# A change to a kernel

A Trainium2 kernel in raw Bass. Each change is traced through the code before it is run; then its result is given, and at the end why.

## The inputs

From the reference program:

~~~python
kernel_name = 'mk_conv_attn_hybrid_d2_conv_nchw512_r4_bd6749'
~~~

The reference program's inputs, by name, type and shape:

~~~text
x: float32 [8, 128, 56, 56]
L0_conv_qkv_w: float32 [384, 128]
L0_conv_rpb: float32 [16, 13, 13]
L0_conv_proj_w: float32 [128, 128]
L0_conv_proj_b: float32 [128]
L1_attn_Wq: float32 [128, 128]
L1_attn_bq: float32 [128]
L1_attn_Wk: float32 [128, 128]
L1_attn_bk: float32 [128]
L1_attn_Wv: float32 [128, 128]
L1_attn_bv: float32 [128]
L1_attn_Wo: float32 [128, 128]
L1_attn_bo: float32 [128]
L1_ffn_qidx: int32 [128, 128]
L1_ffn_scales: float32 [1024]
L1_ffn_W: float32 [128, 128]
~~~

## The kernel

This version passes the check below. Parts that the changes do not touch are left out, as marked.

~~~python
from contextlib import ExitStack
import numpy as np
import concourse.bass as bass
from concourse import mybir
F32 = mybir.dt.float32
BF16 = mybir.dt.bfloat16
I32 = mybir.dt.int32
ALU = mybir.AluOpType
ACT = mybir.ActivationFunctionType
AX = mybir.AxisListType
P = 128
SIDE = 56
TOK = SIDE * SIDE
BLK = 448
NBLK = TOK // BLK
KSZ = 7
NHEADS = 16
NDIM = P // NHEADS
QI, QJ = 2, 4
WI, WJ = QI + KSZ - 1, QJ + KSZ - 1
KEYS = WI * WJ
UNITS = SIDE // QJ
STRIPS = SIDE // QI
PADJ = KSZ // 2
WIDE = SIDE + 2 * PADJ
VROW = SIDE * 2
MASKED = -1.0e30
ROW_TYPES = [0, 1, 2, STRIPS - 2, STRIPS - 1]
S_BANK = [5, 5, 4]
KPAD = 96
PRIMED = 8
TURN_BANKS = [3, 4, 5, 7]
AHEADS = 8
ADIM = P // AHEADS
GH = 4
GROUPS = AHEADS // GH
CHUNKS = -(-TOK // P)
LAST = TOK - (CHUNKS - 1) * P
Q_PARTS = [0, 1, 2, 0, 1, 0]
K_PARTS = [0, 0, 0, 1, 1, 2]
ROWS = len(Q_PARTS) * ADIM
ROWSM = ROWS + 3
AUNITS = GROUPS * NBLK
QCH = 4
QN = BLK // QCH
MAXES = QCH * GH * NBLK
SPREAD_AT, INVERT_AT, PROJECT_AT, UPDATE_AT, TAIL_DONE = 0, 1, 3, 4, 5
MAX_CHUNKS = 23
def max_steps(c):
    return range(-(-MAXES * min(c, MAX_CHUNKS) // MAX_CHUNKS), -(-MAXES * min(c + 1, MAX_CHUNKS) // MAX_CHUNKS))
def max_banks(beside):
    last, steps = {}, []
    for m in range(MAXES):
        if not beside:
            bank = [0, 1, 2, 3, 4][m % 5]
        elif m in range(max_steps(TAIL_DONE).start):
            bank = [4, 5][m % 2]
        else:
            bank = [7, 4, 5][(m - max_steps(TAIL_DONE).start) % 3]
        steps.append((bank, last.get(bank)))
        last[bank] = m
    return steps
def max_step(m):
    return m // (GH * NBLK), m // NBLK % GH, m % NBLK
OWN = 7
NF4 = [-1.0, -0.6961928009986877, -0.5250730514526367, -0.39491748809814453, -0.28444138169288635,
       -0.18477343022823334, -0.09105003625154495, 0.0, 0.07958029955625534, 0.16093020141124725,
       0.24611230194568634, 0.33791524171829224, 0.44070982933044434, 0.5626170039176941,
       0.7229568362236023, 1.0]
NF4_BLOCK = 16
def shape_constants():
    c = np.zeros((P, 4 * P + GH + 3), np.float32)
    p = np.arange(P)
    c[:, 0:P] = np.eye(P)
    c[:, P:2 * P] = 1.0 / P
    c[:, 2 * P:3 * P] = (p[:, None] // 4 == p[None, :] // 4) / 4.0
    c[:, 3 * P:4 * P] = p[:, None] == 32 * (p[None, :] // 32) + ADIM
    c[:, 4 * P:4 * P + GH] = (p[:, None] % 32) // NDIM == np.arange(GH)[None, :]
    c[:, 4 * P + GH] = 1e-5
    c[:, 4 * P + GH + 1] = 1.0
    return c
def window_row(strip):
    return min(max(QI * strip - KSZ // 2, 0), SIDE - WI)
def first_key(i):
    return min(max(i - KSZ // 2, 0), SIDE - KSZ)
def hybrid_block(nc, images, x, consts, qkv_wT, rpb, proj_wT, proj_b, Wq, bq, Wk, bk, Wv, bv, Wo, bo,
                 qidx, scales, WT, out):
    vT_dram = nc.dram_tensor("vT_padded", (SIDE * WIDE, P), F32, kind="Internal").ap()
    with ExitStack() as ctx:
        def sb(name, shape, dt=F32):
            return ctx.enter_context(nc.sbuf_tensor(name, shape, dt))
        def sem(name):
            return ctx.enter_context(nc.semaphore(name))
        X = sb("X", [P, TOK])
        C = sb("C", [P, consts.shape[1]])
# ... lines 96 to 101 left out
        W_q, W_k, W_v = sb("W_q", [P, P]), sb("W_k", [P, P]), sb("W_v", [P, P])
        W_o = sb("W_o", [P, GROUPS, P])
        W_ffn = sb("W_ffn", [P, P])
        bias_cols = sb("bias_cols", [P, 4])
        bv_rows = sb("bv_rows", [P, P])
        nat_bias = sb("nat_bias", [P, len(ROW_TYPES), 3, KEYS])
        KP = sb("KP", [P, GROUPS, GH, TOK], BF16)
        stats = sb("stats", [P, NBLK, 6])
        gn = sb("gn", [P, 12])
        block_max = sb("block_max", [P, GH * QCH, NBLK])
        row_max = sb("row_max", [P, GH * QCH])
        shift = sb("shift", [GH * QCH, 2, QN])
# ... lines 114 to 117 left out
        arena = sb("arena", [P, 32192])
        def part(at, n, dt=F32):
            v = arena[:, at:at + n]
            return v if dt == F32 else v.bitcast(dt)
        QP = part(0, GROUPS * GH * TOK // 2, BF16).rearrange("p (g t) -> p g t", g=GROUPS)
        q_parts = part(12800, 4704, BF16).rearrange("p (n t) -> p n t", n=3)
        k_parts = part(17504, 4704, BF16).rearrange("p (n t) -> p n t", n=3)
        VA = part(22208, 6400).rearrange("p (c h e) -> p c h e", c=CHUNKS, h=AHEADS)
        PB = part(28608, 3584).rearrange("p (s h t) -> p s h t", s=2, h=GH)
        XN = part(28608, TOK)
        SD, SQ = part(0, TOK), part(12800, TOK)
# ... lines 129 to 133 left out
        QB = part(10192, 2 * UNITS * 32).rearrange("p (s u e) -> p s u e", s=2, u=UNITS)
        KS = part(11088, 2 * WI * WIDE).rearrange("p (s n) -> p s n", s=2)
        SC = part(12080, 2 * UNITS * KEYS).rearrange("p (s u k) -> p s u k", s=2, u=UNITS)
        PT = part(14320, 2 * UNITS * P).rearrange("p (s u e) -> p s u e", s=2, u=UNITS)
        VP = part(17904, 2 * UNITS * P).rearrange("p (s u e) -> p s u e", s=2, u=UNITS)
        SUMS = part(21488, 64).rearrange("p (a s n) -> p a s n", a=2, s=2)
        PVM = part(23280, BLK)
        NM = part(23728, 32).rearrange("p (s n) -> p s n", s=2)
        On = part(23760, TOK)
        W_up, codes = part(1000, P), part(1200, P, I32)
        PS = ctx.enter_context(nc.psum_tensor("PS", [P, 8, 512], F32))
# ... lines 145 to 167 left out
        v_ones = sem("v_ones")
        parts_in = [sem("parts_in0"), sem("parts_in1")]
        max_scores, max_read = sem("max_scores"), sem("max_read")
        max_turned, shift_split, shift_in = sem("max_turned"), sem("shift_split"), sem("shift_in")
        sums_log, sums_inverse = sem("sums_log"), sem("sums_inverse")
        shift_negated = sem("shift_negated")
        row_max_in, shift_chain = sem("row_max_in"), sem("shift_chain")
        st_ready, exp_done, pv_done = sem("st_ready"), sem("exp_done"), sem("pv_done")
        attn_read, sums_spread, attn_normed, attn_proj, x_updated = (
# ... lines 177 to 179 left out
        reader = {GN: "dve", NQ: "act", NK: "dve", NV: "act", PROJ: "dve", M2: "dve", V2: "act", AQ: "act",
                  AK: "act", AV: "dve", M3: "dve", V3: "act", FFN: "dve"}
        count = {s: 2 if s == GN else NBLK for s in reader}
        ready_base = {s: sum(count[t] for t in range(s)) for s in reader}
        READY = sum(count.values())
        count[GN] = 1
        freed_base = {s: sum(count[t] for t in range(s) if reader[t] == reader[s]) for s in reader}
        FREED = {e: sum(count[t] for t in reader if reader[t] == e) for e in ("dve", "act")}
        freed = {"dve": freed_dve, "act": freed_act}
        def wait_block(eng, b, stage, j):
            eng.wait_ge(block_ready, b * READY + (ready_base[stage] + j + 1))
        def wait_freed(eng, b, stage, j):
            eng.wait_ge(freed[reader[stage]], b * FREED[reader[stage]] + (freed_base[stage] + j + 1))
        def apart(eng):
            eng.sem_inc(paced, 1)
        def blk(t, j):
            return t[:, j * BLK:(j + 1) * BLK]
        def unit_index(b, unit):
            g, i, d = unit
            return b * AUNITS + (i + (g * NBLK + d))
        def columns(unit):
            g, i, d = unit
            start = i * BLK + d * BLK
            return slice(start, start + BLK) if isinstance(i, int) else bass.ds(start, BLK)
        def unit_queries(unit, h, at=0, n=BLK):
            g, i, d = unit
            start = i * (GH * BLK) + ((d * GH + h) * BLK + at)
            return slice(start, start + n) if isinstance(i, int) else bass.ds(start, n)
        def attention_units(eng, body):
            for g in range(GROUPS):
                body((g, 0, 0), (g, 0, 1), (g - 1, NBLK - 1, 0) if g else None)
                with eng.Fori(1, NBLK - 1) as i:
                    body((g, i, 0), (g, i, 1), (g, i, -1))
                body((g, NBLK - 1, 0), (g + 1, 0, 0) if g + 1 < GROUPS else None, (g, NBLK - 1, -1))
        LAST_UNIT = (GROUPS - 1, NBLK - 1, 0)
        block = ctx.enter_context(nc.Block())
        @block.sync
        def _(sp):
            for s in (biased, turned_read, out_strip, pv_in, exp_done, attn_read, x_updated, pv_done):
                sp.sem_inc(s, PRIMED)
            sp.sem_inc(shift_in, 16 * PRIMED)
            def load(dst, src):
                sp.dma_start(dst, src).then_inc(weights_in, 16)
            load(C[:, :], consts)
            load(W_qkv[:, :], qkv_wT)
            load(W_proj[:, :], proj_wT)
# ... lines 226 to 234 left out
            sp.wait_ge(setup_dve, 1)
            for g in range(GROUPS):
                for j in range(GH):
                    h = g * GH + j
# ... lines 239 to 241 left out
            for t, j0 in enumerate((0, QJ, SIDE - QJ)):
                for qi in range(QI):
                    for qj in range(QJ):
                        j = j0 + qj
                        at = first_key(j) - (j0 - PADJ)
                        rx = first_key(j) - j + KSZ - 1
                        q = qi * QJ + qj
                        sp.dma_start(stage1[q:P:QI * QJ, t, :, at:at + KSZ],
                                     rpb[:, :, rx:rx + KSZ]).then_inc(table_cols_in, 16)
            sp.wait_ge(table_cols_in, 16 * 3 * QI * QJ)
            for r, s in enumerate(ROW_TYPES):
                for q in range(QI * QJ):
                    i = QI * s + q // QJ
                    at = first_key(i) - window_row(s)
                    ry = first_key(i) - i + KSZ - 1
                    sp.dma_start(nat_bias[q:P:QI * QJ, r, :, at * WJ:(at + KSZ) * WJ],
                                 stage1[q:P:QI * QJ, :, ry:ry + KSZ, :].rearrange("p t r k -> p t (r k)")
                                 ).then_inc(table_rows_in, 16)
# ... lines 260 to 263 left out
            sp.wait_ge(vpad_out, 32)
            sp.wait_ge(table_rows_in, 16 * len(ROW_TYPES) * QI * QJ)
            xv = x.rearrange("b c y x -> b c (y x)")
            yv = out.rearrange("b c y x -> b c (y x)")
            def load_values(row, k):
                for ky in range(WI):
                    src = bass.AP(tensor=vT_dram.tensor, offset=(row + ky) * (WIDE * P),
                                  ap=[[P, WJ], [QJ * P, UNITS], [1, P]])
                    sp.dma_start(VP[ky * WJ:(ky + 1) * WJ, k, :, :], src).then_inc(values_in[k], 16)
            with sp.Fori(0, images) as b:
# ... lines 274 to 295 left out
                for g in range(GROUPS):
                    for h in range(GH):
                        c0 = (g * GH + h) * ADIM
                        for n in range(len(Q_PARTS)):
                            sp.dma_start(QP[n * ADIM:(n + 1) * ADIM, g, :].rearrange(
                                             "p (i h t) -> p i h t", h=GH, t=BLK)[:, :, h, :],
                                         q_parts[c0:c0 + ADIM, Q_PARTS[n], :]).then_inc(parts_in[g], 16)
                            sp.dma_start(KP[n * ADIM:(n + 1) * ADIM, g, h, :],
                                         k_parts[c0:c0 + ADIM, K_PARTS[n], :]).then_inc(parts_in[g], 16)
                def send_shift(g, i):
                    unit = (g, i, 0)
                    for n in range(3):
                        sp.wait_ge(shift_split, unit_index(b, unit) * 3 + (n + 1))
                        sp.dma_start(QP[ROWS + n:ROWS + n + 1, g, unit_queries(unit, 0, n=GH * BLK)]
                                     .rearrange("p (o t) -> p o t", t=QN), shift_parts[:, n, :]
                                     ).then_inc(shift_in, 16)
# ... lines 312 to 321 left out
        def _(pool):
# ... lines 323 to 325 left out
            with pool.Fori(0, images) as b:
# ... lines 327 to 333 left out
                def spread_queries(tok0, k):
                    for i in range(QI):
                        src = Qn[:, bass.ds(tok0 + i * SIDE, SIDE)] if not isinstance(tok0, int) else \
                            Qn[:, tok0 + i * SIDE:tok0 + (i + 1) * SIDE]
                        dst = QB[:, k, :, :].rearrange("p u (h i j) -> p u h i j", h=GH, i=QI)[:, :, :, i, :]
                        src = src.rearrange("p (u o j) -> p u o j", o=1, j=QJ).to_broadcast([P, UNITS, GH, QJ])
                        m = head_mask.rearrange("p (o h a) -> p o h a", o=1, a=1).to_broadcast([P, UNITS, GH, QJ])
                        nc.gpsimd.tensor_tensor(dst, src, m, ALU.mult).then_inc(queries_strip, 1)
                def subtract_max(n, k):
                    pool.wait_ge(biased, (n + 1) * 6 + PRIMED)
                    m = NM[:, k, 0:UNITS].rearrange("p (u o) -> p u o", o=1).to_broadcast([P, UNITS, KEYS])
                    nc.gpsimd.tensor_tensor(SC[:, k, :, :], SC[:, k, :, :], m, ALU.add).then_inc(shifted, 1)
                def normalise(n, k):
                    pool.wait_ge(summed, n * 2 + 2)
                    r = SUMS[:, 1, k, 0:UNITS].rearrange("p (u o) -> p u o", o=1).to_broadcast([P, UNITS, KEYS])
                    nc.gpsimd.tensor_tensor(SC[:, k, :, :], SC[:, k, :, :], r, ALU.mult).then_inc(normalised, 1)
# ... lines 350 to 352 left out
                def queries(s, k):
                    if not (isinstance(s, int) and s < 2):
                        pool.wait_ge(scores_in, base + (s - 1))
                    spread_queries(s * (QI * SIDE), k)
                queries(0, 0)
                queries(1, 1)
                with pool.Fori(0, STRIPS // 2 - 1) as t:
                    for k in range(2):
                        subtract_max(base + (t * 2 + k), k)
# ... lines 362 to 369 left out
                def own(ins):
                    ins.then_inc(k_chain, 1)
                    chain[0] += 1
                    pool.wait_ge(k_chain, b * 3 + chain[0])
                    apart(pool)
# ... lines 375 to 377 left out
                nc.gpsimd.tensor_tensor(k_parts[:, 2, :], k_rest, k_parts[:, 1, :],
                                        ALU.subtract).then_inc(k_split, 1)
                nc.gpsimd.memset(VA[:, 0:CHUNKS - 1, :, ADIM:32], 1.0).then_inc(v_ones, 1)
                nc.gpsimd.memset(VA[0:LAST, CHUNKS - 1, :, ADIM:32], 1.0).then_inc(v_ones, 1)
                pool.wait_ge(v_ones, b * 3 + 2)
                apart(pool)
                nc.gpsimd.memset(VA[LAST:P, CHUNKS - 1, :, :], 0.0).then_inc(v_ones, 1)
                pool.wait_ge(v_ones, b * 3 + 3)
                apart(pool)
                def split_shift(unit):
                    u = unit_index(b, unit)
                    pool.wait_ge(shift_negated, u + 1)
                    apart(pool)
                    nc.gpsimd.tensor_copy(shift_parts[:, 0, :], shift[:, 0, :]).then_inc(shift_split, 1)
                    pool.wait_ge(shift_split, u * 3 + 1)
                    nc.gpsimd.tensor_tensor(shift[:, 1, :], shift[:, 0, :], shift_parts[:, 0, :],
                                            ALU.subtract).then_inc(shift_chain, 1)
                    pool.wait_ge(shift_chain, u + 1)
                    apart(pool)
                    nc.gpsimd.tensor_copy(shift_parts[:, 1, :], shift[:, 1, :]).then_inc(shift_split, 1)
                    pool.wait_ge(shift_split, u * 3 + 2)
                    nc.gpsimd.tensor_tensor(shift_parts[:, 2, :], shift[:, 1, :], shift_parts[:, 1, :],
                                            ALU.subtract).then_inc(shift_split, 1)
                def normalise_unit(unit):
                    pool.wait_ge(sums_inverse, unit_index(b, unit) + 1)
                    nc.gpsimd.tensor_tensor(normed[:, :], tail[:, 0, :], tail[:, 1, :], ALU.mult).then_inc(attn_normed, 1)
                def attention_unit(unit, after, before):
                    if before is not None:
                        normalise_unit(before)
                    if after is not None:
                        split_shift(after)
                split_shift((0, 0, 0))
                attention_units(pool, attention_unit)
                normalise_unit(LAST_UNIT)
                wait_freed(pool, b, FFN, NBLK - 1)
        @block.tensor
        def _(pe):
            mm = nc.tensor.matmul
            pe.wait_ge(setup_dve, len(NF4) + 2)
            pe.wait_ge(weights_in, 16 * 22)
            pe.wait_ge(setup_pool, 1)
            mm(PS[:, 0, 0:P], normed[:, 0:P], W_up, start=True, stop=True).then_inc(setup_pe, 1)
            pe.wait_ge(setup_dve, len(NF4) + 3)
            with pe.Fori(0, images) as b:
                for n in range(2):
                    pe.wait_ge(gn_cols, b * 3 + (n + 1))
                    mm(PS[:, 7, n:n + 1], group_w, gn[:, 3 * n:3 * n + 1], start=True,
                       stop=True).then_inc(block_ready, 1)
                pe.wait_ge(gn_cols, b * 3 + 3)
                for j in range(NBLK):
                    mm(PS[:, j, 0:BLK], W_qkv[:, 0:P], blk(XN, j), start=True, stop=True).then_inc(block_ready, 1)
                for j in range(NBLK):
                    wait_freed(pe, b, NQ, j)
                    mm(PS[:, j, 0:BLK], W_qkv[:, P:2 * P], blk(XN, j), start=True, stop=True).then_inc(block_ready, 1)
                for j in range(NBLK):
                    wait_freed(pe, b, NK, j)
                    for c in range(4):
                        t0 = (4 * j + c) * VROW
                        m = mm(PS[0:VROW, j, c * P:(c + 1) * P], XN[:, t0:t0 + VROW], W_qkv[:, 2 * P:3 * P],
                               start=True, stop=True)
                    m.then_inc(block_ready, 1)
                wait_freed(pe, b, NV, NBLK - 1)
                pe.wait_ge(pads_zero, b * 3 + 3)
                base = b * STRIPS
                s_at = [(0, u) if u < 5 else (1, u - 5) if u < 10 else (2, u - 10) for u in range(UNITS)]
                def scores(n, k):
                    pe.wait_ge(keys_strip, n + 1)
# ... lines 445 to 448 left out
                    for u in range(UNITS):
                        bk_, at = s_at[u]
                        for g in range(4):
                            r = slice(32 * g, 32 * g + 32)
                            m = mm(PS[r, bk_, at * KEYS:(at + 1) * KEYS], QB[r, k, u, :],
                                   win[r, :, u * QJ:u * QJ + WJ], start=True, stop=True,
                                   tile_position=(32 * g, 32 * g))
                    m.then_inc(scores_in, 1)
                def turn(n, k):
                    pe.wait_ge(normalised, n + 1)
                    for c in range(4):
                        pe.wait_ge(turned_read, n * 4 + (c - 3 + PRIMED))
                        for u in range(4 * c, min(4 * c + 4, UNITS)):
                            m = nc.tensor.transpose(PS[0:KEYS, TURN_BANKS[c], (u % 4) * P:(u % 4 + 1) * P],
                                                    SC[:, k, u, :], ident)
                        m.then_inc(turned, 1)
                def values(n, k, visit):
                    pe.wait_ge(turned_read, n * 4 + (4 + PRIMED))
                    pe.wait_ge(out_strip, n * 3 + PRIMED)
                    pe.wait_ge(values_in[k], visit)
                    for u in range(UNITS):
                        for g in range(4):
                            m = mm(PS[32 * g:32 * g + 32, 6, 32 * u:32 * u + 32],
                                   VP[0:KPAD, k, u, 32 * g:32 * g + 32], PT[0:KPAD, k, u, 32 * g:32 * g + 32],
                                   start=True, stop=True, tile_position=(0, 32 * g))
                    m.then_inc(pv_in, 1)
                VIS = 16 * WI
# ... lines 476 to 478 left out
                turn(base, 0)
                with pe.Fori(1, STRIPS // 2) as t:
                    scores(base + t * 2, 0)
                    values(base + (t * 2 - 2), 0, b * per + t * VIS)
# ... lines 483 to 490 left out
                for j in range(NBLK):
                    mm(PS[:, j, 0:BLK], W_proj[:, :], blk(On, j), start=True, stop=True).then_inc(block_ready, 1)
                def layer_norm(mean_stage, var_stage, before, visit):
                    for j in range(NBLK):
                        wait_freed(pe, b, before, j) if before is not None else None
                        mm(PS[:, j, 0:BLK], mean_w, blk(X, j), start=True, stop=True).then_inc(block_ready, 1)
                    for j in range(NBLK):
                        wait_freed(pe, b, mean_stage, j)
                        pe.wait_ge(squared, b * (2 * NBLK) + (visit * NBLK + j + 1))
                        mm(PS[:, j, 0:BLK], mean_w, blk(SQ, j), start=True, stop=True).then_inc(block_ready, 1)
                layer_norm(M2, V2, PROJ, 0)
                for j in range(NBLK):
                    wait_freed(pe, b, V2, j)
                    pe.wait_ge(normed_in, b * (2 * NBLK) + (j + 1))
                    mm(PS[:, j, 0:BLK], W_q[:, :], blk(XN, j), start=True, stop=True).then_inc(block_ready, 1)
                for j in range(NBLK):
                    wait_freed(pe, b, AQ, j)
                    mm(PS[:, j, 0:BLK], W_k[:, :], blk(XN, j), start=True, stop=True).then_inc(block_ready, 1)
                for j in range(NBLK):
                    wait_freed(pe, b, AK, j)
                    for c in range(4 * j, min(4 * j + 4, CHUNKS)):
                        n = LAST if c == CHUNKS - 1 else P
                        m = mm(PS[0:n, j, (c % 4) * P:(c % 4 + 1) * P], XN[:, c * P:c * P + n], W_v[:, :],
                               start=True, stop=True)
                    m.then_inc(block_ready, 1)
                wait_freed(pe, b, AV, NBLK - 1)
                def score_for_max(unit, m, beside):
                    q, h, j = max_step(m)
                    bank, read = max_banks(beside)[m]
                    if read is not None:
                        pe.wait_ge(max_read, unit_index(b, unit) * MAXES + (read + 1))
                    mm(PS[0:QN, bank, 0:BLK], QP[0:ROWS, unit[0], unit_queries(unit, h, q * QN, QN)],
                       KP[0:ROWS, unit[0], h, j * BLK:(j + 1) * BLK], start=True, stop=True).then_inc(max_scores, 1)
                def turn_maxima(unit):
                    pe.wait_ge(row_max_in, unit_index(b, unit) + 1)
                    apart(pe)
                    nc.tensor.transpose(PS[0:GH * QCH, 7, 0:QN], row_max[0:QN, :],
                                        ident[0:QN, 0:QN]).then_inc(max_turned, 1)
                def spread(unit):
                    pe.wait_ge(attn_read, unit_index(b, unit) + (1 + PRIMED))
                    pe.wait_ge(x_updated, unit_index(b, unit) + PRIMED)
                    mm(PS[:, 7, 0:BLK], pick_sum, tail[:, 0, :], start=True, stop=True).then_inc(sums_spread, 1)
                def project(unit):
                    pe.wait_ge(attn_normed, unit_index(b, unit) + 1)
                    mm(PS[:, 7, 0:BLK], W_o[:, unit[0], :], normed[:, :], start=True,
                       stop=True).then_inc(attn_proj, 1)
                def attention_unit(unit, after, before):
                    e = unit_index(b, unit)
                    g = unit[0]
                    def weigh(c):
                        pe.wait_ge(exp_done, e * (2 * CHUNKS) + (2 * c + 2 + PRIMED))
                        if c == 0:
                            pe.wait_ge(attn_read, e + PRIMED)
                        for h in range(GH):
                            m = mm(PS[32 * h:32 * h + 32, 6, 0:BLK], VA[:, c, g * GH + h, :],
                                   PB[:, c % 2, h, :], start=(c == 0), stop=(c == CHUNKS - 1),
                                   tile_position=(0, 32 * h))
                        m.then_inc(pv_done, 1)
                    def scores_turned(c, p):
                        n = LAST if c == CHUNKS - 1 else P
                        pe.wait_ge(exp_done, e * (2 * CHUNKS) + (2 * c + p - 1 + PRIMED))
                        if n < P:
                            apart(pe)
                        for h in (2 * p, 2 * p + 1):
                            m = mm(PS[0:n, h, 0:BLK], KP[0:ROWSM, g, h, c * P:c * P + n],
                                   QP[0:ROWSM, g, unit_queries(unit, h)], start=True, stop=True)
                        m.then_inc(st_ready, 1)
                    if after is not None and after[0] != g:
                        pe.wait_ge(parts_in[after[0]], (b + 1) * (16 * 2 * GH * len(Q_PARTS)))
                    for c in range(CHUNKS):
                        steps = list(max_steps(c)) if after is not None else []
                        if c == TAIL_DONE and before is not None and after is not None:
                            pe.wait_ge(x_updated, e + PRIMED)
                            apart(pe)
                        def maxima(n):
                            for m in steps[:n]:
                                score_for_max(after, m, True)
                            del steps[:n]
                        maxima(1 if c else len(steps))
                        if c == 0:
                            pe.wait_ge(shift_in, (e + 1) * (16 * 3) + 16 * PRIMED)
                        scores_turned(c, 0)
                        maxima(1)
                        scores_turned(c, 1)
                        maxima(1)
                        if c > 0:
                            weigh(c - 1)
                        maxima(len(steps))
                        if c == SPREAD_AT and before is not None:
                            spread(before)
                        if c == PROJECT_AT and before is not None:
                            project(before)
                        if c == MAX_CHUNKS and after is not None:
                            turn_maxima(after)
                    weigh(CHUNKS - 1)
                pe.wait_ge(parts_in[0], (b + 1) * (16 * 2 * GH * len(Q_PARTS)))
                for m in range(MAXES):
                    score_for_max((0, 0, 0), m, False)
                turn_maxima((0, 0, 0))
                pe.wait_ge(v_ones, b * 3 + 3)
                attention_units(pe, attention_unit)
                spread(LAST_UNIT)
                project(LAST_UNIT)
                pe.wait_ge(x_updated, b * AUNITS + (AUNITS + PRIMED))
                layer_norm(M3, V3, None, 1)
                for j in range(NBLK):
                    wait_freed(pe, b, V3, j)
                    pe.wait_ge(normed_in, b * (2 * NBLK) + (NBLK + j + 1))
                    mm(PS[:, j, 0:BLK], W_ffn[:, :], blk(XN, j), start=True, stop=True).then_inc(block_ready, 1)
                wait_freed(pe, b, FFN, NBLK - 1)
        @block.scalar
        def _(act):
            act.wait_ge(weights_in, 16 * 22)
            with act.Fori(0, images) as b:
# ... lines 605 to 617 left out
                def keys(n, row, k, first):
                    if not first:
                        act.wait_ge(scores_in, n - 1)
                    src = Kn[:, bass.ds(row * WIDE, WI * WIDE)] if not isinstance(row, int) else \
                        Kn[:, row * WIDE:(row + WI) * WIDE]
                    nc.scalar.activation(KS[:, k, :], src, ACT.Copy).then_inc(keys_strip, 1)
                def exponentials(n, k):
                    act.wait_ge(shifted, n + 1)
                    v = SC[:, k, :, :].rearrange("p u k -> p (u k)")
                    nc.scalar.activation(v, v, ACT.Exp).then_inc(exps, 1)
                def read_turned(n, k):
                    for c in range(4):
                        act.wait_ge(turned, n * 4 + (c + 1))
                        if c == 0:
                            act.wait_ge(pv_in, n + (PRIMED - 1))
                        u0, u1 = 4 * c, min(4 * c + 4, UNITS)
                        nc.scalar.activation(PT[0:KEYS, k, u0:u1, :].rearrange("p u e -> p (u e)"),
                                             PS[0:KEYS, TURN_BANKS[c], 0:(u1 - u0) * P], ACT.Copy).then_inc(turned_read, 1)
                keys(base, window_row(0), 0, True)
                keys(base + 1, window_row(1), 1, True)
                exponentials(base, 0)
                keys(base + 2, window_row(2), 0, False)
                with act.Fori(1, STRIPS // 2 - 2) as t:
                    read_turned(base + (t * 2 - 2), 0)
                    exponentials(base + (t * 2 - 1), 1)
# ... lines 643 to 652 left out
                def layer_norm(mean_stage, var_stage):
                    for j in range(NBLK):
                        wait_freed(act, b, mean_stage, j)
                        nc.scalar.activation(blk(SQ, j), blk(XN, j), ACT.Square).then_inc(squared, 1)
                    for j in range(NBLK):
                        wait_block(act, b, var_stage, j)
                        nc.scalar.activation(blk(SD, j), PS[:, j, 0:BLK], ACT.Ln, bias=eps5).then_inc(freed_act, 1)
                    for j in range(NBLK):
                        if j == 0:
                            wait_freed(act, b, var_stage, NBLK - 1)
                        nc.scalar.activation(blk(SD, j), blk(SD, j), ACT.Exp, scale=-0.5).then_inc(rstd_in, 1)
# ... lines 664 to 670 left out
                def negate_maxima(unit):
                    u = unit_index(b, unit)
                    act.wait_ge(max_turned, u + 1)
                    act.wait_ge(shift_in, u * (16 * 3) + 16 * PRIMED)
                    nc.scalar.activation(shift[:, 0, :], PS[0:GH * QCH, 7, 0:QN], ACT.Copy,
                                         scale=-1.0).then_inc(shift_negated, 1)
                def read_sums(unit):
                    u = unit_index(b, unit)
                    act.wait_ge(pv_done, u * CHUNKS + (CHUNKS + PRIMED))
                    act.wait_ge(x_updated, u + PRIMED)
                    nc.scalar.activation(tail[:, 0, :], PS[:, 6, 0:BLK], ACT.Copy).then_inc(attn_read, 1)
                def invert_sums(unit):
                    u = unit_index(b, unit)
                    act.wait_ge(sums_spread, u + 1)
                    nc.scalar.activation(tail[:, 1, :], PS[:, 7, 0:BLK], ACT.Ln).then_inc(sums_log, 1)
                    act.wait_ge(sums_log, u + 1)
                    nc.scalar.activation(tail[:, 1, :], tail[:, 1, :], ACT.Exp, scale=-1.0).then_inc(sums_inverse, 1)
                def attention_unit(unit, after, before):
                    e = unit_index(b, unit)
                    for c in range(CHUNKS):
                        n = LAST if c == CHUNKS - 1 else P
                        if c == INVERT_AT and before is not None:
                            invert_sums(before)
                        if c == MAX_CHUNKS + 1 and after is not None:
                            negate_maxima(after)
                        for p in range(2):
                            act.wait_ge(st_ready, e * (2 * CHUNKS) + (2 * c + p + 1))
                            if p == 0:
                                act.wait_ge(pv_done, e * CHUNKS + (c - 1 + PRIMED if c else PRIMED))
                            nc.scalar.activation(PB[0:n, c % 2, 2 * p:2 * p + 2, :], PS[0:n, 2 * p:2 * p + 2, 0:BLK],
                                                 ACT.Exp, scale=float(ADIM) ** -0.5).then_inc(exp_done, 1)
                    read_sums(unit)
                negate_maxima((0, 0, 0))
                attention_units(act, attention_unit)
                invert_sums(LAST_UNIT)
                layer_norm(M3, V3)
        @block.vector
        def _(dve):
            V = nc.vector
# ... lines 710 to 715 left out
            for k, value in enumerate(NF4):
                V.tensor_scalar(term, codes, float(k), value, ALU.is_equal, ALU.mult).then_inc(dve_chain, 1)
                dve.wait_ge(dve_chain, k + 1)
                if k == 0:
                    V.tensor_copy(w, term).then_inc(setup_dve, 1)
                else:
                    V.tensor_tensor(w, w, term, ALU.add).then_inc(setup_dve, 1)
                dve.wait_ge(setup_dve, k + 2)
# ... lines 724 to 727 left out
            V.tensor_copy(W_ffn[:, :], PS[:, 0, 0:P]).then_inc(setup_dve, 1)
            dve.wait_ge(table_rows_in, 16 * len(ROW_TYPES) * QI * QJ)
            dve.wait_ge(vpad_out, 32)
            with dve.Fori(0, images) as b:
                chain = [0]
                def own(ins, alone=False):
                    ins.then_inc(dve_chain, 1)
                    chain[0] += 1
                    dve.wait_ge(dve_chain, b * OWN + (len(NF4) + chain[0]))
                    if alone:
                        apart(dve)
# ... lines 739 to 760 left out
                def add_bias(n, k, row_type, first):
# ... lines 762 to 771 left out
                    dve.wait_ge(biased, n * 6 + 5 + PRIMED)
                    V.tensor_reduce(NM[:, k, 0:UNITS], SC[:, k, :, :], AX.X, ALU.max, negate=True).then_inc(biased, 1)
                def sum_up(n, k):
                    dve.wait_ge(exps, n + 1)
                    V.tensor_reduce(SUMS[:, 0, k, 0:UNITS], SC[:, k, :, :], AX.X, ALU.add).then_inc(summed, 1)
                    dve.wait_ge(summed, n * 2 + 1)
                    V.reciprocal(SUMS[:, 1, k, 0:UNITS], SUMS[:, 0, k, 0:UNITS]).then_inc(summed, 1)
                def finish(n, k, tok0):
# ... lines 780 to 786 left out
                    for i in range(QI):
                        o = On[:, tok0 + i * SIDE:tok0 + (i + 1) * SIDE] if isinstance(tok0, int) else \
                            On[:, bass.ds(tok0 + i * SIDE, SIDE)]
                        V.tensor_reduce(o.rearrange("p (u j) -> p u j", u=UNITS), v[:, i], AX.X,
                                        ALU.add).then_inc(out_strip, 1)
                ROW = QI * SIDE
                add_bias(base, 0, 0, True)
                sum_up(base, 0)
                add_bias(base + 1, 1, 1, True)
                sum_up(base + 1, 1)
                with dve.Fori(1, STRIPS // 2 - 1) as t:
                    for k in range(2):
                        add_bias(base + (t * 2 + k), k, 2, False)
# ... lines 800 to 811 left out
                def layer_norm(mean_stage, var_stage, visit):
                    for j in range(NBLK):
                        wait_block(dve, b, mean_stage, j)
                        V.tensor_tensor(blk(XN, j), blk(X, j), PS[:, j, 0:BLK], ALU.subtract).then_inc(freed_dve, 1)
                    for j in range(NBLK):
                        dve.wait_ge(rstd_in, b * (2 * NBLK) + (visit * NBLK + j + 1))
                        V.tensor_tensor(blk(XN, j), blk(XN, j), blk(SD, j), ALU.mult).then_inc(normed_in, 1)
# ... lines 819 to 823 left out
                V.tensor_tensor(q_parts[:, 2, :], q_rest, q_parts[:, 1, :], ALU.subtract).then_inc(q_split, 1)
                for j in range(NBLK):
                    wait_block(dve, b, AV, j)
                    m = min(4, CHUNKS - 4 * j)
                    n = LAST if m == 1 else P
                    V.tensor_tensor(VA[0:n, 4 * j:4 * j + m, :, 0:ADIM],
                                    PS[0:n, j, 0:m * P].rearrange("p (c h e) -> p c h e", c=m, h=AHEADS),
                                    bv_rows[0:n, :].rearrange("p (o h e) -> p o h e", o=1, h=AHEADS)
                                    .to_broadcast([n, m, AHEADS, ADIM]), ALU.add).then_inc(freed_dve, 1)
                def take_max(unit, m, beside):
                    q, h, j = max_step(m)
                    dve.wait_ge(max_scores, unit_index(b, unit) * MAXES + (m + 1))
                    V.tensor_reduce(block_max[0:QN, h * QCH + q, j:j + 1], PS[0:QN, max_banks(beside)[m][0], 0:BLK],
                                    AX.X, ALU.max).then_inc(max_read, 1)
                def row_maxima(unit):
                    dve.wait_ge(max_read, (unit_index(b, unit) + 1) * MAXES)
                    V.tensor_reduce(row_max[0:QN, :], block_max[0:QN, :, :], AX.X, ALU.max).then_inc(row_max_in, 1)
                def update_x(unit):
                    dve.wait_ge(attn_proj, unit_index(b, unit) + 1)
                    xb = X[:, columns(unit)]
                    if unit[0] == 0:
                        ins = V.scalar_tensor_tensor(out=xb, in0=PS[:, 7, 0:BLK], scalar=bias_cols[:, 3:4],
                                                     in1=xb, op0=ALU.add, op1=ALU.add)
                    else:
                        ins = V.tensor_tensor(xb, xb, PS[:, 7, 0:BLK], ALU.add)
                    ins.then_inc(x_updated, 1)
                def attention_unit(unit, after, before):
                    for c in range(CHUNKS):
                        if before is not None and c == UPDATE_AT:
                            update_x(before)
                        for m in max_steps(c) if after is not None else ():
                            take_max(after, m, True)
                        if c == MAX_CHUNKS and after is not None:
                            row_maxima(after)
                for m in range(MAXES):
                    take_max((0, 0, 0), m, False)
                row_maxima((0, 0, 0))
                attention_units(dve, attention_unit)
                update_x(LAST_UNIT)
                dve.wait_ge(x_updated, b * AUNITS + (AUNITS + PRIMED))
                layer_norm(M3, V3, 1)
                for j in range(NBLK):
                    wait_block(dve, b, FFN, j)
                    V.tensor_tensor(blk(X, j), blk(X, j), PS[:, j, 0:BLK], ALU.add).then_inc(freed_dve, 1)
                assert chain[0] == OWN, chain
def kernel(x, L0_conv_qkv_w, L0_conv_rpb, L0_conv_proj_w, L0_conv_proj_b, L1_attn_Wq, L1_attn_bq, L1_attn_Wk,
           L1_attn_bk, L1_attn_Wv, L1_attn_bv, L1_attn_Wo, L1_attn_bo, L1_ffn_qidx, L1_ffn_scales, L1_ffn_W):
    import concourse.bacc as bacc
    from concourse.bass_utils import run_bass_kernel_spmd
    args = {
# ... lines 874 to 880 left out
    for name, a in args.items():
        a = np.ascontiguousarray(a)
        arrays[f"in_{name}"] = a
        aps[name] = nc.dram_tensor(f"in_{name}", a.shape, mybir.dt.from_np(a.dtype), kind="ExternalInput").ap()
    aps["out"] = nc.dram_tensor("out_y", arrays["in_x"].shape, F32, kind="ExternalOutput").ap()
    hybrid_block(nc, arrays["in_x"].shape[0], **aps)
    r = run_bass_kernel_spmd(nc, [arrays], core_ids=[0])
    return r.results[0]["out_y"]
~~~

## The check

Each version is built for the chip and then run in the instruction-level simulator with its race detector on. The run must end, and the outputs must be finite and agree with the reference within bounds. A version can fail by a data race, a semaphore race, a deadlock, NaN or inf, wrong values, a read of memory that it has not written, or a refusal by the build. The simulator fills memory that was never written with NaN and refuses most reads of bytes that still belong to an earlier tile.

## Change 1, to the kernel above

~~~diff
--- before.py
+++ after.py
@@ -47,19 +47,21 @@
 SPREAD_AT, INVERT_AT, PROJECT_AT, UPDATE_AT, TAIL_DONE = 0, 1, 3, 4, 5
 MAX_CHUNKS = 23
 def max_steps(c):
-    return range(-(-MAXES * min(c, MAX_CHUNKS) // MAX_CHUNKS), -(-MAXES * min(c + 1, MAX_CHUNKS) // MAX_CHUNKS))
+    at = (c - MAX_CHUNKS) % CHUNKS
+    return range(-(-MAXES * at // CHUNKS), -(-MAXES * (at + 1) // CHUNKS))
+FIRST_STEPS = max_steps(0).start
 def max_banks(beside):
     last, steps = {}, []
     for m in range(MAXES):
         if not beside:
-            bank = [0, 1, 2, 3, 4][m % 5]
-        elif m in range(max_steps(TAIL_DONE).start):
+            bank = m % 6
+        elif m < max_steps(TAIL_DONE).start:
             bank = [4, 5][m % 2]
         else:
             bank = [7, 4, 5][(m - max_steps(TAIL_DONE).start) % 3]
         steps.append((bank, last.get(bank)))
         last[bank] = m
-    return steps
+    return steps, last
 def max_step(m):
     return m // (GH * NBLK), m // NBLK % GH, m % NBLK
 OWN = 7
@@ -207,10 +209,14 @@
             return slice(start, start + n) if isinstance(i, int) else bass.ds(start, n)
         def attention_units(eng, body):
             for g in range(GROUPS):
-                body((g, 0, 0), (g, 0, 1), (g - 1, NBLK - 1, 0) if g else None)
-                with eng.Fori(1, NBLK - 1) as i:
-                    body((g, i, 0), (g, i, 1), (g, i, -1))
-                body((g, NBLK - 1, 0), (g + 1, 0, 0) if g + 1 < GROUPS else None, (g, NBLK - 1, -1))
+                def near(i, d):
+                    k = g * NBLK + i + d
+                    return (k // NBLK, k % NBLK, 0) if 0 <= k < AUNITS else None
+                body({d: near(0, d) for d in (-1, 0, 1, 2)})
+                with eng.Fori(1, NBLK - 2) as i:
+                    body({d: (g, i, d) for d in (-1, 0, 1, 2)})
+                for i in (NBLK - 2, NBLK - 1):
+                    body({d: near(i, d) for d in (-1, 0, 1, 2)})
         LAST_UNIT = (GROUPS - 1, NBLK - 1, 0)
         block = ctx.enter_context(nc.Block())
         @block.sync
@@ -401,7 +407,8 @@
                 def normalise_unit(unit):
                     pool.wait_ge(sums_inverse, unit_index(b, unit) + 1)
                     nc.gpsimd.tensor_tensor(normed[:, :], tail[:, 0, :], tail[:, 1, :], ALU.mult).then_inc(attn_normed, 1)
-                def attention_unit(unit, after, before):
+                def attention_unit(units):
+                    unit, after, before = units[0], units[1], units[-1]
                     if before is not None:
                         normalise_unit(before)
                     if after is not None:
@@ -516,9 +523,13 @@
                 wait_freed(pe, b, AV, NBLK - 1)
                 def score_for_max(unit, m, beside):
                     q, h, j = max_step(m)
-                    bank, read = max_banks(beside)[m]
+                    u = unit_index(b, unit)
+                    bank, read = max_banks(beside)[0][m]
                     if read is not None:
-                        pe.wait_ge(max_read, unit_index(b, unit) * MAXES + (read + 1))
+                        pe.wait_ge(max_read, u * MAXES + (read + 1))
+                    elif beside and bank != 7:
+                        last = max_banks(unit != (0, 1, 0))[1][bank]
+                        pe.wait_ge(max_read, u * MAXES + (last + 1 - MAXES))
                     mm(PS[0:QN, bank, 0:BLK], QP[0:ROWS, unit[0], unit_queries(unit, h, q * QN, QN)],
                        KP[0:ROWS, unit[0], h, j * BLK:(j + 1) * BLK], start=True, stop=True).then_inc(max_scores, 1)
                 def turn_maxima(unit):
@@ -534,7 +545,8 @@
                     pe.wait_ge(attn_normed, unit_index(b, unit) + 1)
                     mm(PS[:, 7, 0:BLK], W_o[:, unit[0], :], normed[:, :], start=True,
                        stop=True).then_inc(attn_proj, 1)
-                def attention_unit(unit, after, before):
+                def attention_unit(units):
+                    unit, after, before = units[0], units[1], units[-1]
                     e = unit_index(b, unit)
                     g = unit[0]
                     def weigh(c):
@@ -555,18 +567,19 @@
                             m = mm(PS[0:n, h, 0:BLK], KP[0:ROWSM, g, h, c * P:c * P + n],
                                    QP[0:ROWSM, g, unit_queries(unit, h)], start=True, stop=True)
                         m.then_inc(st_ready, 1)
-                    if after is not None and after[0] != g:
-                        pe.wait_ge(parts_in[after[0]], (b + 1) * (16 * 2 * GH * len(Q_PARTS)))
                     for c in range(CHUNKS):
-                        steps = list(max_steps(c)) if after is not None else []
+                        later = units[1 if c < MAX_CHUNKS else 2]
+                        steps = list(max_steps(c)) if later is not None else []
+                        if c == MAX_CHUNKS and later is not None and later[0] != g:
+                            pe.wait_ge(parts_in[later[0]], (b + 1) * (16 * 2 * GH * len(Q_PARTS)))
                         if c == TAIL_DONE and before is not None and after is not None:
                             pe.wait_ge(x_updated, e + PRIMED)
                             apart(pe)
                         def maxima(n):
                             for m in steps[:n]:
-                                score_for_max(after, m, True)
+                                score_for_max(later, m, True)
                             del steps[:n]
-                        maxima(1 if c else len(steps))
+                        maxima(1)
                         if c == 0:
                             pe.wait_ge(shift_in, (e + 1) * (16 * 3) + 16 * PRIMED)
                         scores_turned(c, 0)
@@ -586,6 +599,8 @@
                 pe.wait_ge(parts_in[0], (b + 1) * (16 * 2 * GH * len(Q_PARTS)))
                 for m in range(MAXES):
                     score_for_max((0, 0, 0), m, False)
+                for m in range(FIRST_STEPS):
+                    score_for_max((0, 1, 0), m, True)
                 turn_maxima((0, 0, 0))
                 pe.wait_ge(v_ones, b * 3 + 3)
                 attention_units(pe, attention_unit)
@@ -685,7 +700,8 @@
                     nc.scalar.activation(tail[:, 1, :], PS[:, 7, 0:BLK], ACT.Ln).then_inc(sums_log, 1)
                     act.wait_ge(sums_log, u + 1)
                     nc.scalar.activation(tail[:, 1, :], tail[:, 1, :], ACT.Exp, scale=-1.0).then_inc(sums_inverse, 1)
-                def attention_unit(unit, after, before):
+                def attention_unit(units):
+                    unit, after, before = units[0], units[1], units[-1]
                     e = unit_index(b, unit)
                     for c in range(CHUNKS):
                         n = LAST if c == CHUNKS - 1 else P
@@ -833,7 +849,7 @@
                 def take_max(unit, m, beside):
                     q, h, j = max_step(m)
                     dve.wait_ge(max_scores, unit_index(b, unit) * MAXES + (m + 1))
-                    V.tensor_reduce(block_max[0:QN, h * QCH + q, j:j + 1], PS[0:QN, max_banks(beside)[m][0], 0:BLK],
+                    V.tensor_reduce(block_max[0:QN, h * QCH + q, j:j + 1], PS[0:QN, max_banks(beside)[0][m][0], 0:BLK],
                                     AX.X, ALU.max).then_inc(max_read, 1)
                 def row_maxima(unit):
                     dve.wait_ge(max_read, (unit_index(b, unit) + 1) * MAXES)
@@ -847,17 +863,21 @@
                     else:
                         ins = V.tensor_tensor(xb, xb, PS[:, 7, 0:BLK], ALU.add)
                     ins.then_inc(x_updated, 1)
-                def attention_unit(unit, after, before):
+                def attention_unit(units):
+                    unit, after, before = units[0], units[1], units[-1]
                     for c in range(CHUNKS):
                         if before is not None and c == UPDATE_AT:
                             update_x(before)
-                        for m in max_steps(c) if after is not None else ():
-                            take_max(after, m, True)
                         if c == MAX_CHUNKS and after is not None:
                             row_maxima(after)
+                        later = units[1 if c < MAX_CHUNKS else 2]
+                        for m in max_steps(c) if later is not None else ():
+                            take_max(later, m, True)
                 for m in range(MAXES):
                     take_max((0, 0, 0), m, False)
                 row_maxima((0, 0, 0))
+                for m in range(FIRST_STEPS):
+                    take_max((0, 1, 0), m, True)
                 attention_units(dve, attention_unit)
                 update_x(LAST_UNIT)
                 dve.wait_ge(x_updated, b * AUNITS + (AUNITS + PRIMED))
~~~

### Trace

1. Hunks in order.
- `max_steps` is rotated by `MAX_CHUNKS` over all 25 chunks, and `FIRST_STEPS` is new. `max_banks(False)` uses six banks, and `max_banks` also returns `last`.
- `attention_units` passes a dict of units -1, 0, 1, 2. Its loop is shortened to `Fori(1, NBLK - 2)`, with two peeled bodies after it.
- Pool and ScalarE `attention_unit` only unpack the dict.
- `score_for_max` gains a wait on `max_read` for the first use of banks 4 and 5.
- TensorE moves the `parts_in` wait, takes `later` for its steps, and cuts the first burst at c = 0 to one step. It issues nine steps of (0,1,0) before `turn_maxima((0, 0, 0))`.
- VectorE indexes `[0][m][0]`, moves `row_maxima` ahead of the chunk's `take_max`, uses `later`, and takes nine steps in its prologue.

2. Numbers for the schedule: MAXES = 4·4·7 = 112, CHUNKS = 25, QN = 112. At c = 23, `at` is 0 and the steps are 0..4. At c = 24 they are 5..8, at c = 0 they are 9..13, and at c = 5 `at` is 7 and the start is ceil(31.36) = 32. At c = 22, `at` is 24 and the steps are 108..111. The rotation covers 0..111 once, and FIRST_STEPS = 9 matches the steps of c = 23 and c = 24 that unit (0,1,0) has no earlier body for.

3. Does each unit get 112 steps on both engines? Unit 0 takes all 112 in the prologue. Unit 1 takes 0..8 in the prologue and 9..111 in unit 0's chunks 0..22 through `units[1]`. Unit 2 takes 0..8 in unit 0's chunks 23 and 24 through `units[2]`, then the rest in unit 1. Unit 12 has `units[2]` = None and so adds none at c = 23; unit 13 has both None. VectorE uses the same expression `units[1 if c < MAX_CHUNKS else 2]`, so order and counts agree on both queues.

4. Unit names. `Fori(1, 5)` gives i = 1..4, and at i = 4, d = 2 names block 6. The peeled i = 5 in group 0 has `near(5, 2)`: k = 7, which is (1,0,0). At i = 6, `near(6, 1)` is (1,0,0) and `near(6, 2)` is (1,1,0). In group 1, `near(0, -1)` is k = 6, which is (0,6,0). In group 1, `near(6, 1)` is k = 14 and gives None. `unit_index` for (g, i, 2) is b·14 + i + g·7 + 2, which is correct.

5. Is group 1's QP or KP read before its DMA lands? The first read is unit 5, c = 23, m = 0. Just ahead of it stands `if c == MAX_CHUNKS and later is not None and later[0] != g`, waiting for all of `parts_in[1]`. Unit 6 repeats that wait for (1,1,0). Later reads follow on the same queue. The maxima read only rows 0..95, while `send_shift` writes rows 96..98.

6. Banks in the prologue. The unbeside steps use banks 0..5. Bank 5 is new there, and its previous reader is stage AV, covered by `wait_freed(pe, b, AV, NBLK - 1)`. The last uses are bank 4 at m = 106 and bank 5 at m = 107. For (0,1,0), m = 0, `unit != (0, 1, 0)` is False, so `max_banks(False)` gives 106, and the wait is u·112 + 107 - 112, which is 107 at u = 1. That is the count after read 106. m = 1 waits for 108 in the same way. m = 2 waits for 113, which VectorE reaches after `row_maxima((0, 0, 0))`, and that needs only its own 112 reads. No cycle.

7. Banks in steady state. Beside, bank 4 ends at m = 111 ((111-32)%3 = 1), bank 5 at 109 and bank 7 at 110. At unit 0, c = 23, unit 2's m = 0 waits for 2·112 + 112 - 112 = 224, so unit 1's read 111 is complete. m = 1 waits for 222, the count after read 109. m = 33 on bank 4 waits on m = 30, and m = 34 on bank 5 waits on m = 31. For a looped unit the comparison meets d = 1 or 2 against 0, or g = 1 against 0, so it selects the beside table. How a symbolic i compares is not printed, but no looped unit equals the literal tuple in its last field.

8. Bank 7. The first maximum there is m = 32 at c = 5, with no `max_read` wait. `pe.wait_ge(x_updated, e + PRIMED)` precedes it and orders `update_x(before)`. In unit 0 `before` is None. The earlier contents are the turned maxima, read by `negate_maxima`, and the `shift_in` wait at c = 0 follows that read through the split and DMA. Steps 0..31 never touch bank 7, so chunks 23, 24 and 0..4 leave it to `turn_maxima`, `spread` and `project`. `turn_maxima` waits for `row_max_in`, which follows read 110. The next `spread` waits for `attn_read`, which ScalarE issues after `negate_maxima`.

9. Banks 0..3. The last prologue reads (m = 108..111) use them, and `scores_turned` writes them in unit 0. `turn_maxima((0, 0, 0))` still stands between, and its wait on `row_max_in` requires all 112 reads. The nine extra matmuls before it use only banks 4 and 5.

10. `block_max` is a single buffer. Can unit e+2's maxima overwrite it before unit e+1's rows are reduced? At c = 23 VectorE runs `row_maxima(after)` and then `take_max(later, m, True)`. The prologue has the same order. Formerly TensorE's transpose also lay between them; now program order alone does. This is a write after a read on one engine: the Trainium skill's PSUM page gives VectorE's queue as strict FIFO, and its VectorE page warns about same-engine reads after writes, where stale data is seen. Here the reduce's reads stream ahead of the next reduce's first write. The reverse direction, `row_maxima` reading the last maxima, keeps its `max_read` wait for (u+1)·112. That semaphore is raised by VectorE alone and cannot run past that value before `row_maxima`.

11. `row_max` is rewritten at the next unit's c = 23. That `row_maxima` needs m = 111, whose matmul TensorE issued after the transpose that read `row_max`. The matmul's completion follows, since matmuls complete in program order.

12. Deadlock check at c = 23. TensorE needs reads 0..2 of `later` before reaching `turn_maxima`. VectorE passes `row_maxima` on its own counts, then serves those reads. Nothing on VectorE there waits for `max_turned`. At c = 4 `update_x` needs `attn_proj`, issued by TensorE at the end of c = 3. Steps 23..27 of c = 3 are served by VectorE before c = 4. ScalarE's `invert_sums` at c = 1 needs the spread from the end of c = 0, whose steps 9..13 VectorE serves freely. `shift_in` at c = 0 comes from the previous unit's turn and does not depend on the steps now placed after it.

13. Ends. After unit 13, `layer_norm(M3, V3, None, 1)` writes banks 0..6 behind the `x_updated` wait. VectorE queued every maxima read before that update. The next image starts with `max_read` at 14·112 more, matching `unit_index`. The send loop on the sync queue is partly left out; `send_shift` itself is unchanged.

14. Weighing. Counts, banks and waits agree in the prologue, middle and tail. The riskiest new access is the early `take_max(later, 0, True)` write into `block_max`, closed by the moved `row_maxima(after)` standing ahead of it on the in-order VectorE queue. The residual risk is a detector that wants a semaphore even for that order. The forecast is that the version passes.

Verdict before the run: it passes the check (chance of passing: 84 in 100).

### Result

The version was refused by the build.

~~~text
ValueError: Cannot take boolean of RuntimeValue at compile time! Try & or | instead
  line 217, in attention_units: body({d: (g, i, d) for d in (-1, 0, 1, 2)})
  line 582, in attention_unit: maxima(1)
  line 580, in maxima: score_for_max(later, m, True)
  line 531, in score_for_max: last = max_banks(unit != (0, 1, 0))[1][bank]
~~~

## Why change 1 failed

Another version passed the same check. Against the failing version:

~~~diff
--- before.py
+++ after.py
@@ -528,7 +528,8 @@
                     if read is not None:
                         pe.wait_ge(max_read, u * MAXES + (read + 1))
                     elif beside and bank != 7:
-                        last = max_banks(unit != (0, 1, 0))[1][bank]
+                        second = isinstance(unit[1], int) and unit == (0, 1, 0)
+                        last = max_banks(not second)[1][bank]
                         pe.wait_ge(max_read, u * MAXES + (last + 1 - MAXES))
                     mm(PS[0:QN, bank, 0:BLK], QP[0:ROWS, unit[0], unit_queries(unit, h, q * QN, QN)],
                        KP[0:ROWS, unit[0], h, j * BLK:(j + 1) * BLK], start=True, stop=True).then_inc(max_scores, 1)
@@ -854,6 +855,7 @@
                 def row_maxima(unit):
                     dve.wait_ge(max_read, (unit_index(b, unit) + 1) * MAXES)
                     V.tensor_reduce(row_max[0:QN, :], block_max[0:QN, :, :], AX.X, ALU.max).then_inc(row_max_in, 1)
+                    dve.wait_ge(row_max_in, unit_index(b, unit) + 1)
                 def update_x(unit):
                     dve.wait_ge(attn_proj, unit_index(b, unit) + 1)
                     xb = X[:, columns(unit)]
~~~

The rule is in the message: a `RuntimeValue` has no truth value while the program is being built. `Fori` yields such a value as `i`, and `body({d: (g, i, d) for d in (-1, 0, 1, 2)})` places it second in each unit.

At c = 23, `later` is `units[2]`, that is `(0, i, 2)` in group 0. Its m = 0 uses bank 4 with `read` None, so the new branch runs `unit != (0, 1, 0)`. Python compares tuples from the left: 0 equals 0, then `i` is compared with 1 and the result is asked for its truth. The 2 against 0 in the last place is never reached. Earlier chunks do not get this far, since steps 9..31 have a `read` and the first use of bank 7 is excluded. In group 1 the first fields already differ.

The repair's `isinstance(unit[1], int) and unit == (0, 1, 0)` short-circuits for a looped unit, and `max_banks(not second)` keeps the intended table: only the literal second unit follows the prologue's bank order. This cures the fault, because no looped unit is ever the one that needs the prologue table.

On a chip. The build refuses this version, so no program exists and nothing reaches a chip.

The trace in hindsight. Step 7 reached the line and closed it wrongly: "no looped unit equals the literal tuple in its last field". It assumed that a difference in the last field decides the comparison, and set aside how a symbolic `i` compares as not printed. Left-to-right tuple comparison meets `i` before `d` whenever g is 0. The printed helpers `columns` and `unit_queries` both test `isinstance(i, int)`, which shows that `i` may be no plain integer and needs a guard before Python decisions.

Step 12 also miscounts: c = 3 holds steps 23..26, and step 27 opens c = 4. That does not alter its deadlock argument. Step 10 closed the `block_max` overwrite on queue order alone. Issue order is not completion order, so that closure was not earned. The passing version also adds `dve.wait_ge(row_max_in, unit_index(b, unit) + 1)` after the `row_maxima` reduce, which orders that overwrite by a semaphore; it has no part in the build error. Whether the failing version would also race there is not run.

To carry over. When a change adds a Python comparison or branch on a tuple or index that can carry a `Fori` value, evaluate it field by field from the left for a looped unit. A later field that differs does not stop an earlier runtime field from being tested.
